# A change to a kernel

A Trainium2 kernel in Tile for eight cores. Each change is traced through the code before it is run; then its result is given, and at the end why.

## The inputs

From the reference program:

~~~python
kernel_name = 'mk_seq_postln_d1_jaxref_r8_08e32f'
~~~

The reference program's inputs, by name, type and shape, before any split over the cores:

~~~text
L0_attn_input_feature: bfloat16 [32, 256, 128]
L0_attn_Wq: bfloat16 [128, 128]
L0_attn_bq: bfloat16 [128]
L0_attn_Wk: bfloat16 [128, 128]
L0_attn_bk: bfloat16 [128]
L0_attn_Wv: bfloat16 [128, 128]
L0_attn_bv: bfloat16 [128]
L0_attn_Wfb: bfloat16 [256, 128]
L0_attn_bfb: bfloat16 [128]
L0_attn_Wo: bfloat16 [128, 128]
L0_attn_bo: bfloat16 [128]
L0_attn_g1: bfloat16 [128]
L0_attn_b1: bfloat16 [128]
L0_attn_g2: bfloat16 [128]
L0_attn_b2: bfloat16 [128]
L0_ffn_gate_w: bfloat16 [8, 128]
L0_ffn_w1: bfloat16 [8, 128, 128]
L0_ffn_w2: bfloat16 [8, 128, 128]
L0_ffn_w3: bfloat16 [8, 128, 128]
L0_ffn_w1s: bfloat16 [1, 128, 128]
L0_ffn_w2s: bfloat16 [1, 128, 128]
L0_ffn_w3s: bfloat16 [1, 128, 128]
~~~

## The kernel

This version passes the check below. Lines that stand in the diff are not repeated here, as marked.

~~~python
import numpy as np
import ml_dtypes
# ... lines 3 to 8 stand in the diff
BF = mybir.dt.bfloat16
F32 = mybir.dt.float32
SHARD = ("core_a", "core_b", "hbm")
def input_shard_spec():
    return {"L0_attn_input_feature": (SHARD, None, None)}
def _constants():
    ident = np.eye(128)
    zsel = np.zeros((128, 240))
    bsel = np.zeros((128, 8, 128))
    for ch in range(128):
        zsel[ch, 112 + ch // 8] = 1.0
        for c in range(8):
            bsel[16 * c + ch // 8, c, ch] = 1.0
    return (
# ... lines 23 to 28 stand in the diff
class Plan:
# ... lines 30 to 36 stand in the diff
            assert r in self.writer, r
        for a in after:
# ... lines 39 to 45 stand in the diff
    def order(self):
        ops, n = self.ops, len(self.ops)
        succ = [[] for _ in range(n)]
        for i, o in enumerate(ops):
            for d in o["deps"]:
                succ[d].append(i)
        tail = [0.0] * n
        for i in range(n - 1, -1, -1):
            tail[i] = min(c for _, c in ops[i]["eng"]) + self.CROSS + max((tail[s] for s in succ[i]), default=0.0)
        bank_of = {}
        for o in ops:
            for kind, key in o["opens"]:
                bank_of[key] = kind
        users = {k: set() for k in bank_of}
        for i, o in enumerate(ops):
            for r in o["reads"] + o["writes"]:
                k = r.split("/")[0]
# ... lines 63 to 68 stand in the diff
            best = None
            for i in left:
                o = ops[i]
                if any(d not in end for d in o["deps"]):
                    continue
                need, ok, bank_t = {}, True, 0.0
                for kind, _ in o["opens"]:
                    need[kind] = need.get(kind, 0) + 1
                for kind, c in need.items():
                    if len(free[kind]) < c:
                        ok = False
                        break
                    bank_t = max(bank_t, sorted(free[kind])[c - 1] + self.CROSS)
                if not ok:
                    continue
                cand = None
                for e, c in o["eng"]:
# ... lines 86 to 91 stand in the diff
                if best is None or key < best[0]:
                    best = (key, i, cand)
            assert best is not None, "no operation can start"
            _, i, (t, e, c) = best
            o = ops[i]
# ... lines 97 to 102 stand in the diff
            for r in {r.split("/")[0] for r in o["reads"] + o["writes"]}:
                if r in users:
                    users[r].discard(i)
                    if not users[r]:
                        free[bank_of[r]].append(max(end[j] for j in range(n) if j in end and any(q.split("/")[0] == r for q in ops[j]["reads"] + ops[j]["writes"])))
                        del users[r]
        res.sort()
        self.length = max(end.values())
        return [(i, e) for _, _, i, e in res]
def kernel(tc, ins, outs):
    nc = tc.nc
    A = {k.split("_", 2)[2]: v for k, v in ins.items()}
    x_in = A["input_feature"]
    out = outs[0]
    ca, cb = _constants()
    ca_d = nc.inline_tensor(ca, "const_a")
    cb_d = nc.inline_tensor(cb, "const_b")
    V, S, G, T, Y = nc.vector, nc.scalar, nc.gpsimd, nc.tensor, nc.sync
    ENG = {"V": V, "S": S, "G": G, "T": T, "Y": Y}
    with tc.sbuf_pool(name="const", bufs=1) as cp, tc.sbuf_pool(name="work", bufs=4) as wp, \
            tc.psum_pool(name="ps", bufs=1) as pp:
        P = Plan({"bk": 6, "tb": 2})
        x_sb = cp.tile([128, 8, 128], BF, name="x_sb")
# ... lines 126 to 132 stand in the diff
        cB = cp.tile([128, 8, 128], BF, name="cB")
        wo = cp.tile([128, 128], BF, name="wo")
        w1 = cp.tile([128, 9, 128], BF, name="w1")
        w2 = cp.tile([128, 9, 128], BF, name="w2")
# ... lines 137 to 151 stand in the diff
            vT = cp.tile([128, 258], BF, name=f"vT{b}")
            F = cp.tile([128, 3, 258], BF, name=f"F{b}")
            G.memset(kT[:, 0:258:257], 0.0)
            G.memset(vT[:, 0:258:257], 0.0)
            G.memset(F[:, 1:3, 0:258:257], 0.0)
            kTs.append(kT); vTs.append(vT); Fs.append(F)
        for i, n in enumerate(["g2", "b2", "bfb", "bo"]):
            G.dma_start(out=rowb[i : i + 1, :], in_=A[n][:].unsqueeze(0))
# ... lines 160 to 182 stand in the diff
        w2c = cp.tile([128, 9, 128], BF, name="w2c")
        t = {}
        def sb(key, shape, dtype=BF, name=None):
            t[key] = wp.tile(shape, dtype, name=name or key.rstrip("0123456789"))
            return t[key]
        def bank(key):
            t[key] = pp.tile([128, 512], F32, name="bk", bufs=6)
            return t[key]
# ... lines 191 to 204 stand in the diff
        P.op([("T", 0.05)], f, ["rowb", "cA"], ["cb_ps"], [("tb", "cb_ps")])
        P.op([("V", 0.075)], lambda _: V.tensor_copy(out=colb[:], in_=t["cb_ps"][:, 0:12]), ["cb_ps"], ["colb"])
        P.op([("V", 0.075)], lambda _: V.tensor_copy(out=col2[:], in_=t["cb_ps"][:, 0:2]), ["cb_ps"], ["col2"])
        def centre(w, wc, lo, n, wk, key):
            sm = cp.tile([128, n], F32, name=key + "_sm")
            P.op([("V", 0.07 + 0.135 * n)], lambda _: V.tensor_reduce(out=sm[:], in_=w[:, lo : lo + n, :], axis=AX.X, op=OP.add), [wk], [key + "s"])
# ... lines 211 to 223 stand in the diff
                if mul is None:
                    G.tensor_scalar(out=ve[:], in0=src(), scalar1=eps, scalar2=None, op0=OP.add)
                else:
                    G.tensor_scalar(out=ve[:], in0=src(), scalar1=mul, scalar2=eps, op0=OP.mult, op1=OP.add)
            P.op([("G", 0.18)], f1, reads, [key + "ve"])
# ... lines 229 to 239 stand in the diff
                        sb(key + "st", [128, 2, 6], F32), sb(key + "mv", [128, 2, 2], F32)
                    V.bn_stats(out=t[key + "st"][:, i, :], in_=src())
                P.op([("V", 0.2)], f1, [key + "in"] + ([key + "st0"] if i else []), [key + f"st{i}"])
                P.op([("V", 0.075)], lambda _: V.bn_aggr(out=t[key + "mv"][:, i, :], in_=t[key + "st"][:, i, :]), [key + f"st{i}"], [key + f"mv{i}"])
            L = k("l")
# ... lines 245 to 251 stand in the diff
                        sb(k("z"), [128, 2, 128])
                    V.tensor_scalar(out=t[k("z")][:, i, :], in0=x_sb[:, 2 * b + i, :], scalar1=t[L + "mv"][:, i, 0:1],
                                    scalar2=t[L + "rs"][:, i : i + 1], op0=OP.subtract, op1=OP.mult)
                P.op([("V", 0.223)], f1, [L + "rs"] + ([k("z0_")] if i else []), [k(f"z{i}_")])
            def f1(_):
                tp = tbank(k("zt"))
                for i in range(2):
                    T.transpose(tp[:, i * 128 : i * 128 + 128], t[k("z")][:, i, :], ident)
            P.op([("T", 0.2)], f1, [k("z0_"), k("z1_")], [k("zt")], [("tb", k("zt"))])
# ... lines 261 to 267 stand in the diff
                    T.matmul(p[:, 256 * i : 256 * i + 256], lhsT=wqkv[:, i, :], rhs=t[k("xT")][:], start=True, stop=True)
            P.op([("T", 0.4)], f1, [k("xT"), "wqkv"], [k("qk")], [("bk", k("qk"))])
# ... lines 270 to 278 stand in the diff
                for c in range(8):
                    T.matmul(sc, lhsT=zsel[:, 112 - 16 * c : 240 - 16 * c], rhs=t[k("pr")][:, :, 32 * c : 32 * c + 32], start=(c == 0), stop=(c == 7))
            P.op([("T", 0.6)], f1, [k("pr")], [k("sc")], [("bk", k("sc"))])
# ... lines 282 to 291 stand in the diff
                for c in range(8):
                    T.matmul(pa[:, :, 32 * c : 32 * c + 32], lhsT=cB[:, c, :], rhs=t[k("p")][:, 0:2, :], start=True, stop=True, skip_group_check=True)
                    T.matmul(pc[:, 32 * c : 32 * c + 32], lhsT=cB[:, c, :], rhs=t[k("p")][:, 2, :], start=True, stop=True, skip_group_check=True)
            P.op([("T", 0.7)], f1, [k("p"), "cB"], [k("pa"), k("pc")], [("bk", k("pa")), ("bk", k("pc"))])
            P.op([("S", 0.1)], lambda _: S.mul(F[:, 0, 0:258:257], vT[:, 1:257:255], 1.0 / 3.0), [k("vT")], [k("Fe")])
            P.op([("V", 0.602)], lambda _: V.tensor_tensor(out=F[:, 0:2, 1:257], in0=t[k("pa")][:].rearrange("p (j n) -> p j n", j=2), in1=_windows(vT, 2, 256), op=OP.mult), [k("pa"), k("vT")], [k("Fa")])
            P.op([("V", 0.335)], lambda _: V.tensor_tensor(out=F[:, 2, 1:257], in0=t[k("pc")][:, 0:256], in1=vT[:, 2:258], op=OP.mult), [k("pc"), k("vT")], [k("Fc")])
            def f1(_):
                o_ps = bank(k("o"))
                for i in range(2):
                    mm = [(t[k("xT")][:, i:256:2], cen), (bfb_b, cen)]
                    for j in range(3):
                        mm.append((F[:, j, i : i + 255 : 2], wfc[:, 0, :]))
                        mm.append((F[:, j, i + 2 : i + 257 : 2], wfc[:, 1, :]))
                    for q, (l, r) in enumerate(mm):
                        T.matmul(o_ps[:, i * 128 : i * 128 + 128], lhsT=l, rhs=r, start=(q == 0), stop=(q == len(mm) - 1), skip_group_check=True)
            P.op([("T", 1.7)], f1, [k("xT"), "colb", k("Fa"), k("Fc"), k("Fe"), "wfc"], [k("o")], [("bk", k("o"))])
            N = k("n")
            for i in range(2):
                def f1(_, i=i):
                    if i == 0:
# ... lines 313 to 319 stand in the diff
                tp = tbank(k("yt"))
                for i in range(2):
                    T.transpose(tp[:, i * 128 : i * 128 + 128], t[k("y")][:, i, :], ident)
            P.op([("T", 0.2)], f1, [k("y")], [k("yt")], [("tb", k("yt"))])
            P.op([("S", 0.45)], lambda _: S.activation(out=sb(k("yT"), [128, 256])[:], in_=t[k("yt")][:, 0:256], func=AF.Identity, bias=b2, scale=g2), [k("yt"), "col2"], [k("yT")])
            def f1(_):
                a_ps = bank(k("a"))
                for i in range(2):
                    o = a_ps[:, i * 128 : i * 128 + 128]
                    T.matmul(o, lhsT=t[k("yT")][:, i * 128 : i * 128 + 128], rhs=wo[:], start=True, stop=False, skip_group_check=True)
                    T.matmul(o, lhsT=bo_b, rhs=ident, start=False, stop=True, skip_group_check=True)
            P.op([("T", 0.4)], f1, [k("yT"), "wo", "colb"], [k("a")], [("bk", k("a"))])
# ... lines 332 to 338 stand in the diff
                def f1(_, i=i):
                    if i == 0:
                        sb(M + "st", [128, 2, 6], F32), sb(M + "mv", [128, 2, 2], F32)
                    V.bn_stats(out=t[M + "st"][:, i, :], in_=t[k("r")][:, i, :])
                P.op([("V", 0.2)], f1, [k("r")] + ([M + "st0"] if i else []), [M + f"st{i}"])
                P.op([("V", 0.075)], lambda _, i=i: V.bn_aggr(out=t[M + "mv"][:, i, :], in_=t[M + "st"][:, i, :]), [M + f"st{i}"], [M + f"mv{i}"])
            pow_rstd(lambda: t[M + "mv"][:, :, 1], 2, None, 1e-5, M, [M + "mv0", M + "mv1"])
            for i in range(2):
                P.op([("V", 0.223)], lambda _, i=i: V.tensor_scalar(out=x1_sb[:, 2 * b + i, :], in0=t[k("r")][:, i, :], scalar1=t[M + "mv"][:, i, 0:1],
                                                                    scalar2=t[M + "rs"][:, i : i + 1], op0=OP.subtract, op1=OP.mult), [M + "rs", k("r")], [k(f"x1{i}_")])
            def f1(_):
                tp = tbank(k("xt"))
                for i in range(2):
                    T.transpose(tp[:, i * 128 : i * 128 + 128], x1_sb[:, 2 * b + i, :], ident)
            P.op([("T", 0.2)], f1, [k("x10_"), k("x11_")], [k("xt")], [("tb", k("xt"))])
            def f1(e):
                o, i = x1T[:, 256 * b : 256 * b + 256], t[k("xt")][:, 0:256]
                S.copy(out=o, in_=i) if e == "S" else V.tensor_copy(out=o, in_=i)
            P.op([("S", 0.264), ("V", 0.2)], f1, [k("xt")], [k("x1T")])
        def router(c):
            C = str(c)
            k = lambda s: "r" + s + C
            xs = [f"x1T{2 * c}", f"x1T{2 * c + 1}"]
            def f1(_):
                lg = bank(k("lg"))
                for i in range(4):
                    T.matmul(lg[:, 8 * i : 8 * i + 8], lhsT=x1T[:, c * 512 + i * 128 : c * 512 + i * 128 + 128], rhs=colb[:, 4:12], start=True, stop=True, skip_group_check=True)
            P.op([("T", 0.2)], f1, xs + ["colb"], [k("lg")], [("bk", k("lg"))])
            lg = lambda: t[k("lg")][:, 0:32].rearrange("p (t e) -> p t e", t=4)
            def f1(_):
                mx = sb(k("mx"), [128, 4, 8], F32)
                for i in range(4):
                    V.max(out=mx[:, i, :], in_=lg()[:, i, :])
# ... lines 372 to 381 stand in the diff
            P.op([("V", 0.1)], lambda _: V.tensor_tensor(out=sb(k("s"), [128, 8, 4])[:].rearrange("p e t -> p t e"), in0=t[k("em")][:], in1=t[k("zi")][:].unsqueeze(2).to_broadcast([128, 4, 8]), op=OP.mult), [k("em"), k("zi")], [k("s")])
            P.op([("T", 0.1)], lambda _: T.transpose(tbank(k("st"))[0:32, 0:128], t[k("s")][:].rearrange("p e t -> p (e t)"), ident), [k("s")], [k("st")], [("tb", k("st"))])
            P.op([("V", 0.13)], lambda _: V.tensor_copy(out=sb(k("sT"), [32, 128])[:], in_=t[k("st")][0:32, 0:128]), [k("st")], [k("sT")])
            sd = tc.dram_tile([32, 128], BF, name=f"sd{c}")
            sbc = cp.tile([128, 8, 512], BF, name=f"sb{c}")
            P.op([("Y", 2.0)], lambda _: Y.dma_start(out=sd[:, :], in_=t[k("sT")][:]), [k("sT")], [k("sd")])
            for q in range(2):
                P.op([("Y" if q == 0 else "Y2", 3.3)], lambda _, q=q: Y.dma_start(
                    out=sbc[:, 4 * q : 4 * q + 4, :],
                    in_=sd[16 * q : 16 * q + 16, :].rearrange("a p -> (a p)").unsqueeze(0).to_broadcast([128, 2048])), [k("sd")], [k(f"sb{q}_")])
            return sbc
        def phase2(c, sbc):
            C = str(c)
            xs = [f"x1T{2 * c}", f"x1T{2 * c + 1}"]
            xc = x1T[:, c * 512 : c * 512 + 512]
            ac = "acc" + C
            def f1(_):
                acc = bank(ac)
                for i in range(4):
                    T.matmul(acc[:, i * 128 : i * 128 + 128], lhsT=x1T[:, c * 512 + i * 128 : c * 512 + i * 128 + 128], rhs=cen, start=(i == 0), stop=False, skip_group_check=True)
            prev = P.op([("T", 0.3)], f1, xs, [ac + "/8"], [("bk", ac)])
            P.writer[ac] = prev
            for n, e in enumerate((8, 0, 1, 2, 3, 4, 5, 6, 7)):
                k = lambda s, e=e: s + C + "e" + str(e)
                if e == 8:
                    xk = xs
                    xe = lambda: xc
                else:
                    xk = [k("xe")]
                    xe = lambda k=k: t[k("xe")][:]
# ... lines 412 to 418 stand in the diff
                def f1(_, k=k, e=e, xe=xe):
                    T.matmul(bank(k("B"))[:], lhsT=w3[:, e, :], rhs=xe(), start=True, stop=True)
                P.op([("T", 0.3)], f1, xk + ["w3"], [k("B")], [("bk", k("B"))])
# ... lines 422 to 428 stand in the diff
                P.op([("V", 0.6)], f1, [k("B"), k("sa")], [k("h")])
                def f1(_, k=k, e=e):
# ... lines 431 to 465 stand in the diff
~~~

## The check

Each version is built for the chip and then run in the instruction-level simulator with its race detector on. The run must end, and the outputs must be finite and agree with the reference within bounds. A version can fail by a data race, a semaphore race, a deadlock, NaN or inf, wrong values, a read of memory that it has not written, or a refusal by the build. The simulator fills memory that was never written with NaN and refuses most reads of bytes that still belong to an earlier tile. Tile gives a tile its slot at its first write; tiles of one tag take their slots in the order in which the code first writes them, while other ready work may be reordered; a deadlock over slots is found when the kernel is built.

## Change 1, to the kernel above

~~~diff
--- before.py
+++ after.py
@@ -3,6 +3,7 @@
 import concourse.bass as bass
 import concourse.tile as tile
 from concourse import mybir
+from concourse.libnrt import PhysicalAddress, get_dma_mask_from_physical, logical_to_physical_core_id
 AF = mybir.ActivationFunctionType
 OP = mybir.AluOpType
 AX = mybir.AxisListType
@@ -23,6 +24,16 @@
         np.concatenate([ident, ident - 1.0 / 128.0, zsel], 1).astype(ml_dtypes.bfloat16),
         bsel.reshape(128, 1024).astype(ml_dtypes.bfloat16),
     )
+def _routes(node):
+    phys = [logical_to_physical_core_id(lg, node, trn_type="TRN2") for lg in range(128)]
+    masks = [get_dma_mask_from_physical(p, phys[lg - lg % 8]) for lg, p in enumerate(phys)]
+    res = {}
+    for lg, p in enumerate(phys):
+        first = lg - lg % 8
+        root = PhysicalAddress.from_phys(phys[first])
+        total = sum(bin(m).count("1") for m in masks[first : first + 8])
+        res[p] = (lg % 8, root.rid, root.pnc, masks[lg], total)
+    return res
 def _windows(t, n, count):
     a = t[:]
     return bass.AP(tensor=a.tensor, offset=a.offset, ap=[list(a.ap[0]), [1, n], [1, count]])
@@ -30,7 +41,7 @@
     SAME, CROSS = 0.12, 0.19
     def __init__(self, banks):
         self.ops, self.writer, self.readers, self.cap = [], {}, {}, banks
-    def op(self, engines, fn, reads=(), writes=(), opens=(), ready=0.0, after=(), prio=0.0):
+    def op(self, engines, fn, reads=(), writes=(), opens=(), ready=0.0, after=(), prio=0.0, tbl=None):
         i = len(self.ops)
         deps = {self.writer[r] for r in reads if r in self.writer}
         for r in reads:
@@ -39,7 +50,7 @@
             deps |= set(a) if isinstance(a, (list, set, tuple)) else {a}
         for w in writes:
             self.writer[w] = i
-        self.ops.append(dict(eng=engines, fn=fn, deps=deps, reads=list(reads), opens=list(opens), ready=ready, prio=prio, writes=list(writes)))
+        self.ops.append(dict(eng=engines, fn=fn, deps=deps, reads=list(reads), opens=list(opens), ready=ready, prio=prio, writes=list(writes), tbl=tbl))
         for r in list(reads) + list(writes):
             self.readers.setdefault(r, []).append(i)
         return i
@@ -63,6 +74,7 @@
                 if k in users:
                     users[k].add(i)
         free = {k: [0.0] * c for k, c in self.cap.items()}
+        cur_tbl = "E"
         end, engine_of, t_eng = {}, {}, {}
         left, res = set(range(n)), []
         while left:
@@ -86,6 +98,8 @@
                     t = max(o["ready"], bank_t, t_eng.get(e, 0.0))
                     for d in o["deps"]:
                         t = max(t, end[d] + (self.SAME if engine_of[d] == e else self.CROSS))
+                    if o["tbl"] not in (None, cur_tbl):
+                        c += 1.28
                     if cand is None or t + c < cand[0] + cand[2]:
                         cand = (t, e, c)
                 key = (round(cand[0] / 0.15), -(tail[i] + o["prio"]), i)
@@ -97,6 +111,7 @@
             for kind, _ in o["opens"]:
                 free[kind].remove(min(free[kind]))
             end[i], engine_of[i] = t + c, e
+            cur_tbl = o["tbl"] or cur_tbl
             t_eng[e] = t + c
             left.discard(i)
             res.append((t, len(res), i, e))
@@ -126,7 +141,8 @@
         xr = x_in[:, :, :].rearrange("b (p t) d -> p b t d", t=2)
         xv = x_sb[:].rearrange("p (b t) d -> p b t d", t=2)
         cA = cp.tile([128, 496], BF, name="cA")
-        rowa = cp.tile([5, 128], BF, name="rowa")
+        rowa = cp.tile([2, 128], BF, name="rowa")
+        rowc = cp.tile([3, 128], BF, name="rowc")
         rowb = cp.tile([12, 128], BF, name="rowb")
         wqkv = cp.tile([128, 3, 128], BF, name="wqkv")
         wfb = cp.tile([128, 2, 128], BF, name="wfb")
@@ -137,15 +153,15 @@
         w3 = cp.tile([128, 9, 128], BF, name="w3")
         Y.dma_start(out=xv[:, 0], in_=xr[:, 0])
         S.dma_start(out=cA[:], in_=ca_d[:, :])
-        for i, n in enumerate(["g1", "b1"]):
-            S.dma_start(out=rowa[i : i + 1, :], in_=A[n][:].unsqueeze(0))
+        S.dma_start(out=rowa[0:1, :], in_=A["g1"][:].unsqueeze(0))
         S.preload_act_table_set("natural_log_exp_and_others")
         mhalf = cp.tile([128, 8], F32, name="mhalf")
         eps6 = cp.tile([128, 1], F32, name="eps6")
         kTs, vTs, Fs = [], [], []
+        G.dma_start(out=rowa[1:2, :], in_=A["b1"][:].unsqueeze(0))
         G.memset(eps6[:], 1e-6)
         for i, n in enumerate(["bq", "bk", "bv"]):
-            G.dma_start(out=rowa[2 + i : 3 + i, :], in_=A[n][:].unsqueeze(0))
+            G.dma_start(out=rowc[i : i + 1, :], in_=A[n][:].unsqueeze(0))
         G.memset(mhalf[:], -0.5)
         for b in range(4):
             kT = cp.tile([128, 258], BF, name=f"kT{b}")
@@ -160,23 +176,26 @@
         G.dma_start(out=rowb[4:12, :], in_=A["gate_w"][:, :])
         for i, n in enumerate(["Wq", "Wk", "Wv"]):
             Y.dma_start(out=wqkv[:, i, :], in_=A[n][:, :])
-        Y.dma_start(out=xv[:, 1], in_=xr[:, 1])
-        Y.dma_start(out=xv[:, 2:4], in_=xr[:, 2:4])
+        Y.dma_start(out=xv[:, 1:4], in_=xr[:, 1:4])
+        Y.dma_start(out=w2[:, 0:8, :], in_=A["w2"][:, :, :].rearrange("e p d -> p e d"))
         Y.dma_start(out=cB[:], in_=cb_d[:, :].rearrange("p (c d) -> p c d", c=8))
         Y.dma_start(out=wfb[:], in_=A["Wfb"][:, :].rearrange("(s p) d -> p s d", p=128))
         Y.dma_start(out=wo[:], in_=A["Wo"][:, :])
-        for w, n in ((w2, "w2"), (w1, "w1"), (w3, "w3")):
+        Y.dma_start(out=w2[:, 8, :], in_=A["w2s"][0, :, :])
+        for w, n in ((w1, "w1"), (w3, "w3")):
             Y.dma_start(out=w[:, 0:8, :], in_=A[n][:, :, :].rearrange("e p d -> p e d"))
             Y.dma_start(out=w[:, 8, :], in_=A[n + "s"][0, :, :])
         ident, cen, zsel = cA[:, 0:128], cA[:, 128:256], cA[:, 256:496]
         x1_sb = cp.tile([128, 8, 128], BF, name="x1_sb")
         x1T = cp.tile([128, 1024], BF, name="x1T")
         y_sb = cp.tile([128, 8, 128], BF, name="y_sb")
-        every = cp.tile([128, 8, 1024], BF, name="every")
-        cola = cp.tile([128, 5], F32, name="cola")
+        land = [cp.tile([128, 8, 256 * n], BF, name=f"land{i}") for i, n in enumerate((2, 1, 1))]
+        cola = cp.tile([128, 2], F32, name="cola")
+        colc = cp.tile([128, 3], F32, name="colc")
         colb = cp.tile([128, 12], BF, name="colb")
         col2 = cp.tile([128, 2], F32, name="col2")
-        g1, b1, bq, bk, bv = (cola[:, i : i + 1] for i in range(5))
+        g1, b1 = cola[:, 0:1], cola[:, 1:2]
+        bq, bk, bv = (colc[:, i : i + 1] for i in range(3))
         g2, b2 = col2[:, 0:1], col2[:, 1:2]
         bfb_b, bo_b = colb[:, 2:3].to_broadcast([128, 128]), colb[:, 3:4].to_broadcast([128, 128])
         wfc = cp.tile([128, 2, 128], BF, name="wfc")
@@ -191,14 +210,16 @@
         def tbank(key):
             t[key] = pp.tile([128, 512], BF, name="tb", bufs=2)
             return t[key]
-        for k, r in (("x0", 2.3), ("x1", 4.6), ("x2", 5.2), ("x3", 5.2), ("cA", 2.6), ("rowa", 4.6), ("wqkv", 4.5), ("cB", 6.5),
-                     ("wfb", 6.5), ("wo", 7.0), ("w2", 9.0), ("w1", 11.0), ("w3", 13.0), ("rowb", 7.5)):
+        for k, r in (("x0", 2.3), ("x1", 5.3), ("x2", 5.3), ("x3", 5.3), ("cA", 2.9), ("rowa", 3.8), ("rowc", 5.5), ("wqkv", 4.3), ("cB", 8.0),
+                     ("wfb", 8.5), ("wo", 9.0), ("w2", 7.0), ("w2s", 9.2), ("w1", 10.5), ("w3", 12.3), ("rowb", 8.0)):
             P.op([("D" + k, 0.0)], None, writes=[k], ready=r)
-        def f(_):
-            tp = tbank("ca_ps")
-            T.transpose(tp[:, 0:5], rowa[:], ident[0:5, 0:5])
-        P.op([("T", 0.05)], f, ["rowa", "cA"], ["ca_ps"], [("tb", "ca_ps")])
-        P.op([("V", 0.075)], lambda _: V.tensor_copy(out=cola[:], in_=t["ca_ps"][:, 0:5]), ["ca_ps"], ["cola"])
+        def row_cols(row, n, cols, key):
+            def f(_):
+                T.transpose(tbank(key + "_ps")[:, 0:n], row[:], ident[0:n, 0:n])
+            P.op([("T", 0.05)], f, [key, "cA"], [key + "_ps"], [("tb", key + "_ps")])
+            P.op([("V", 0.075), ("S", 0.08)], lambda e: (S.copy if e == "S" else V.tensor_copy)(out=cols[:], in_=t[key + "_ps"][:, 0:n]), [key + "_ps"], ["c" + key])
+        row_cols(rowa, 2, cola, "rowa")
+        row_cols(rowc, 3, colc, "rowc")
         def f(_):
             tp = tbank("cb_ps")
             T.transpose(tp[:, 0:12], rowb[:], ident[0:12, 0:12])
@@ -211,13 +232,13 @@
             P.op([("G", 0.18)], lambda _: G.tensor_scalar(out=sm[:], in0=sm[:], scalar1=1.0 / 128.0, scalar2=None, op0=OP.mult), [key + "s"], [key + "m"])
             P.op([("G", 0.1 + 0.24 * n)], lambda _: G.tensor_tensor(out=wc[:, lo : lo + n, :], in0=w[:, lo : lo + n, :], in1=sm[:].unsqueeze(2).to_broadcast([128, n, 128]), op=OP.subtract), [key + "m"], [key])
         centre(wfb, wfc, 0, 2, "wfb", "wfc")
-        def act_rstd(src, n, mul, key, reads):
+        def act_rstd(src, n, mul, key, reads, after=()):
             def f1(_):
                 S.activation(out=sb(key + "ln", [128, n], F32)[:], in_=src(), func=AF.Ln, bias=eps6[:], scale=mul)
-            a = P.op([("S", 0.19)], f1, reads, [key + "ln"])
+            a = P.op([("S", 0.19)], f1, reads, [key + "ln"], after=after, tbl="E")
             def f2(_):
                 S.activation(out=sb(key + "rs", [128, n], F32)[:], in_=t[key + "ln"][:], func=AF.Exp, scale=-0.5)
-            return [a, P.op([("S", 0.095)], f2, [key + "ln"], [key + "rs"])]
+            return [a, P.op([("S", 0.095)], f2, [key + "ln"], [key + "rs"], tbl="E")]
         def pow_rstd(src, n, mul, eps, key, reads):
             def f1(_):
                 ve = sb(key + "ve", [128, n], F32)
@@ -229,11 +250,12 @@
             def f2(_):
                 G.tensor_tensor(out=sb(key + "rs", [128, n], F32)[:], in0=t[key + "ve"][:], in1=mhalf[:, 0:n], op=OP.pow)
             P.op([("G", 0.34 + 0.16 * n)], f2, [key + "ve"], [key + "rs"])
-        exps, gelus, tanhs = [], [], []
+        exps, gelus, tanhs = ([], []), ([], []), []
         def phase1(b):
             B = str(b)
             kT, vT, F = kTs[b], vTs[b], Fs[b]
             k = lambda s: s + B
+            hold = [gelus[0]] if b >= 2 else []
             def bn(src, key, i):
                 def f1(_):
                     if i == 0:
@@ -245,7 +267,7 @@
             P.writer[L + "in"] = P.writer["x" + B]
             for i in range(2):
                 bn(lambda i=i: x_sb[:, 2 * b + i, :], L, i)
-            exps.extend(act_rstd(lambda: t[L + "mv"][:, :, 1], 2, 1.0, L, [L + "mv0", L + "mv1"]))
+            exps[b // 2].extend(act_rstd(lambda: t[L + "mv"][:, :, 1], 2, 1.0, L, [L + "mv0", L + "mv1"]))
             for i in range(2):
                 def f1(_, i=i):
                     if i == 0:
@@ -261,7 +283,7 @@
             def f1(_):
                 S.activation(out=sb(k("xT"), [128, 256])[:].rearrange("c (p t) -> c t p", t=2),
                              in_=t[k("zt")][:, 0:256].rearrange("c (t p) -> c t p", t=2), func=AF.Identity, bias=b1, scale=g1)
-            P.op([("S", 0.45)], f1, [k("zt"), "cola"], [k("xT")])
+            P.op([("S", 0.45)], f1, [k("zt"), "crowa"], [k("xT")])
             def f1(_):
                 p = bank(k("qk"))
                 for i in range(2):
@@ -270,9 +292,9 @@
             def f1(_):
                 T.matmul(bank(k("vp"))[:, 0:256], lhsT=wqkv[:, 2, :], rhs=t[k("xT")][:], start=True, stop=True)
             P.op([("T", 0.2)], f1, [k("xT"), "wqkv"], [k("vp")], [("bk", k("vp"))])
-            P.op([("S", 0.36)], lambda _: S.activation(out=sb(k("qT"), [128, 256])[:], in_=t[k("qk")][:, 0:256], func=AF.Identity, bias=bq), [k("qk")], [k("qT")])
-            P.op([("S", 0.36)], lambda _: S.activation(out=kT[:, 1:257], in_=t[k("qk")][:, 256:512], func=AF.Identity, bias=bk), [k("qk")], [k("kT")])
-            P.op([("S", 0.36)], lambda _: S.activation(out=vT[:, 1:257], in_=t[k("vp")][:, 0:256], func=AF.Identity, bias=bv), [k("vp")], [k("vT")])
+            P.op([("S", 0.36)], lambda _: S.activation(out=sb(k("qT"), [128, 256])[:], in_=t[k("qk")][:, 0:256], func=AF.Identity, bias=bq), [k("qk"), "crowc"], [k("qT")])
+            P.op([("S", 0.36)], lambda _: S.activation(out=kT[:, 1:257], in_=t[k("qk")][:, 256:512], func=AF.Identity, bias=bk), [k("qk"), "crowc"], [k("kT")])
+            P.op([("S", 0.36)], lambda _: S.activation(out=vT[:, 1:257], in_=t[k("vp")][:, 0:256], func=AF.Identity, bias=bv), [k("vp"), "crowc"], [k("vT")])
             P.op([("V", 0.47)], lambda _: V.tensor_tensor(out=sb(k("pr"), [128, 3, 256])[:], in0=t[k("qT")][:].unsqueeze(1).to_broadcast([128, 3, 256]), in1=_windows(kT, 3, 256), op=OP.mult), [k("qT"), k("kT")], [k("pr")])
             def f1(_):
                 sc = bank(k("sc"))[:, 0:96].rearrange("p (j n) -> p j n", j=3)
@@ -282,10 +304,17 @@
             scv = lambda: t[k("sc")][:, 0:96].rearrange("p (j n) -> p j n", j=3)
             P.op([("V", 0.165)], lambda _: V.tensor_reduce(out=sb(k("m"), [128, 32], F32)[:], in_=scv().rearrange("p j n -> p n j"), axis=AX.X, op=OP.max), [k("sc")], [k("m")])
             P.op([("V", 0.169)], lambda _: V.tensor_tensor(out=sb(k("d"), [128, 3, 32], F32)[:], in0=scv(), in1=t[k("m")][:].unsqueeze(1).to_broadcast([128, 3, 32]), op=OP.subtract), [k("m"), k("sc")], [k("d")])
-            exps.append(P.op([("S", 0.173)], lambda _: S.activation(out=sb(k("e"), [128, 3, 32], F32)[:], in_=t[k("d")][:], func=AF.Exp, scale=float(1.0 / np.sqrt(8.0))), [k("d")], [k("e")]))
-            P.op([("V", 0.169)], lambda _: V.tensor_reduce(out=sb(k("zs"), [128, 32], F32)[:], in_=t[k("e")][:].rearrange("p j n -> p n j"), axis=AX.X, op=OP.add), [k("e")], [k("zs")])
+            exps[b // 2].append(P.op([("S", 0.173)], lambda _: S.activation(out=sb(k("e"), [128, 3, 32], F32)[:], in_=t[k("d")][:], func=AF.Exp, scale=float(1.0 / np.sqrt(8.0))), [k("d")], [k("e")], after=hold, tbl="E"))
+            def f1(g):
+                zs = sb(k("zs"), [128, 32], F32)
+                if g == "V":
+                    V.tensor_reduce(out=zs[:], in_=t[k("e")][:].rearrange("p j n -> p n j"), axis=AX.X, op=OP.add)
+                else:
+                    G.tensor_tensor(out=zs[:], in0=t[k("e")][:, 0, :], in1=t[k("e")][:, 1, :], op=OP.add)
+                    G.tensor_tensor(out=zs[:], in0=zs[:], in1=t[k("e")][:, 2, :], op=OP.add)
+            P.op([("V", 0.169), ("G", 0.32)], f1, [k("e")], [k("zs")])
             P.op([("V", 0.269)], lambda _: V.reciprocal(out=sb(k("zr"), [128, 32], F32)[:], in_=t[k("zs")][:]), [k("zs")], [k("zr")])
-            P.op([("V", 0.169)], lambda _: V.tensor_tensor(out=sb(k("p"), [128, 3, 32])[:], in0=t[k("e")][:], in1=t[k("zr")][:].unsqueeze(1).to_broadcast([128, 3, 32]), op=OP.mult), [k("zr"), k("e")], [k("p")])
+            P.op([("V", 0.169), ("G", 0.26)], lambda g: ENG[g].tensor_tensor(out=sb(k("p"), [128, 3, 32])[:], in0=t[k("e")][:], in1=t[k("zr")][:].unsqueeze(1).to_broadcast([128, 3, 32]), op=OP.mult), [k("zr"), k("e")], [k("p")])
             def f1(_):
                 pa = bank(k("pa"))[:].rearrange("p (j n) -> p j n", j=2)
                 pc = bank(k("pc"))
@@ -313,7 +342,7 @@
                         sb(N + "ss", [128, 2], F32)
                     S.activation(out=sb(N + "junk", [128, 128], BF, "junk")[:], in_=t[k("o")][:, i * 128 : i * 128 + 128], func=AF.Square, accum_out=t[N + "ss"][:, i : i + 1])
                 P.op([("S", 0.25)], f1, [k("o")] + ([N + "ss0"] if i else []), [N + f"ss{i}"])
-            exps.extend(act_rstd(lambda: t[N + "ss"][:], 2, 1.0 / 128.0, N, [N + "ss0", N + "ss1"]))
+            exps[b // 2].extend(act_rstd(lambda: t[N + "ss"][:], 2, 1.0 / 128.0, N, [N + "ss0", N + "ss1"], hold))
             P.op([("V", 0.335)], lambda _: V.tensor_tensor(out=sb(k("y"), [128, 2, 128])[:], in0=t[k("o")][:, 0:256].rearrange("p (t d) -> p t d", t=2),
                                                            in1=t[N + "rs"][:].unsqueeze(2).to_broadcast([128, 2, 128]), op=OP.mult), [k("o"), N + "rs"], [k("y")])
             def f1(_):
@@ -332,7 +361,7 @@
         def phase1b(b):
             B = str(b)
             k = lambda s: s + B
-            gelus.append(P.op([("S", 0.264)], lambda _: S.activation(out=sb(k("g"), [128, 2, 128])[:], in_=t[k("a")][:, 0:256].rearrange("p (t d) -> p t d", t=2), func=AF.Gelu), [k("a")], [k("g")], after=[exps]))
+            gelus[b // 2].append(P.op([("S", 0.264)], lambda _: S.activation(out=sb(k("g"), [128, 2, 128])[:], in_=t[k("a")][:, 0:256].rearrange("p (t d) -> p t d", t=2), func=AF.Gelu), [k("a")], [k("g")], after=[exps[0]] + ([exps[1]] if b >= 2 else []), tbl="G"))
             P.op([("V", 0.2)], lambda _: V.tensor_tensor(out=sb(k("r"), [128, 2, 128])[:], in0=t[k("g")][:], in1=x_sb[:, 2 * b : 2 * b + 2, :], op=OP.add), [k("g")], [k("r")])
             M = k("h")
             for i in range(2):
@@ -372,10 +401,15 @@
             P.op([("V", 0.3)], f1, [k("lg")], [k("mx")])
             P.op([("V", 0.1)], lambda _: V.tensor_tensor(out=sb(k("dl"), [128, 4, 8], F32)[:], in0=lg(), in1=t[k("mx")][:, :, 0:1].to_broadcast([128, 4, 8]), op=OP.subtract), [k("mx"), k("lg")], [k("dl")])
             P.op([("V", 0.1)], lambda _: V.tensor_tensor(out=sb(k("mk"), [128, 4, 8], F32)[:], in0=lg(), in1=t[k("mx")][:, :, 1:2].to_broadcast([128, 4, 8]), op=OP.is_ge), [k("mx"), k("lg")], [k("mk")])
-            tanhs.append(P.op([("S", 0.12)], lambda _: S.activation(out=sb(k("th"), [128, 4, 8], F32)[:], in_=t[k("dl")][:], func=AF.Tanh, scale=0.5), [k("dl")], [k("th")], after=[exps]))
-            P.op([("V", 0.085)], lambda _: V.tensor_scalar(out=sb(k("dn"), [128, 4, 8], F32)[:], in0=t[k("th")][:], scalar1=-1.0, scalar2=1.0, op0=OP.mult, op1=OP.add), [k("th")], [k("dn")])
-            P.op([("V", 0.269)], lambda _: V.reciprocal(out=sb(k("di"), [128, 4, 8], F32)[:], in_=t[k("dn")][:]), [k("dn")], [k("di")])
-            P.op([("V", 0.1)], lambda _: V.scalar_tensor_tensor(out=sb(k("el"), [128, 4, 8], F32)[:], in0=t[k("th")][:], scalar=1.0, in1=t[k("di")][:], op0=OP.add, op1=OP.mult), [k("di"), k("th")], [k("el")])
+            def sigm():
+                P.op([("V", 0.085)], lambda _: V.tensor_scalar(out=sb(k("dn"), [128, 4, 8], F32)[:], in0=t[k("th")][:], scalar1=-1.0, scalar2=1.0, op0=OP.mult, op1=OP.add), [k("th")], [k("dn")])
+                P.op([("V", 0.269)], lambda _: V.reciprocal(out=sb(k("di"), [128, 4, 8], F32)[:], in_=t[k("dn")][:]), [k("dn")], [k("di")])
+                P.op([("V", 0.1)], lambda _: V.scalar_tensor_tensor(out=sb(k("el"), [128, 4, 8], F32)[:], in0=t[k("th")][:], scalar=1.0, in1=t[k("di")][:], op0=OP.add, op1=OP.mult), [k("di"), k("th")], [k("el")])
+            if c == 0:
+                exps[1].append(P.op([("S", 0.12)], lambda _: S.activation(out=sb(k("el"), [128, 4, 8], F32)[:], in_=t[k("dl")][:], func=AF.Exp), [k("dl")], [k("el")], after=[gelus[0]], tbl="E"))
+            else:
+                tanhs.append(P.op([("S", 0.12)], lambda _: S.activation(out=sb(k("th"), [128, 4, 8], F32)[:], in_=t[k("dl")][:], func=AF.Tanh, scale=0.5), [k("dl")], [k("th")], after=[exps[0], exps[1]]))
+                sigm()
             P.op([("V", 0.1)], lambda _: V.tensor_reduce(out=sb(k("zl"), [128, 4], F32)[:], in_=t[k("el")][:], axis=AX.X, op=OP.add), [k("el")], [k("zl")])
             P.op([("V", 0.09)], lambda _: V.reciprocal(out=sb(k("zi"), [128, 4], F32)[:], in_=t[k("zl")][:]), [k("zl")], [k("zi")])
             P.op([("V", 0.1)], lambda _: V.tensor_tensor(out=sb(k("em"), [128, 4, 8], F32)[:], in0=t[k("el")][:], in1=t[k("mk")][:], op=OP.mult), [k("el"), k("mk")], [k("em")])
@@ -412,7 +446,7 @@
                     def f1(g, k=k, e=e):
                         t[k("xe")] = wp.tile([128, 512], BF, name="xe", bufs=16)
                         ENG[g].tensor_tensor(out=t[k("xe")][:], in0=sbc[:, e, :], in1=xc, op=OP.mult)
-                    P.op([("V", 0.335), ("G", 0.95)], f1, [f"rsb{e // 4}_{C}"] if False else ["rsb%d_%s" % (e // 4, C)] + xs, [k("xe")])
+                    P.op([("V", 0.335), ("G", 1.1)], f1, [f"rsb{e // 4}_{C}"] if False else ["rsb%d_%s" % (e // 4, C)] + xs, [k("xe")])
                 def f1(_, k=k, e=e, xe=xe):
                     T.matmul(bank(k("A"))[:], lhsT=w1[:, e, :], rhs=xe(), start=True, stop=True)
                 P.op([("T", 0.3)], f1, xk + ["w1"], [k("A")], [("bk", k("A"))])
@@ -422,7 +456,7 @@
                 def f1(_, k=k):
                     t[k("sa")] = wp.tile([128, 512], BF, name="sa", bufs=18)
                     S.activation(out=t[k("sa")][:], in_=t[k("A")][:], func=AF.Silu)
-                P.op([("S", 0.478)], f1, [k("A")], [k("sa")], after=[exps, gelus, tanhs])
+                P.op([("S", 0.478)], f1, [k("A")], [k("sa")], after=[exps[0], exps[1], gelus[0], gelus[1]], tbl="S")
                 def f1(_, k=k):
                     t[k("h")] = wp.tile([128, 512], BF, name="h", bufs=18)
                     V.tensor_tensor(out=t[k("h")][:], in0=t[k("B")][:], in1=t[k("sa")][:], op=OP.mult)
@@ -431,35 +465,52 @@
                     for i in range(4):
                         T.matmul(t[ac][:, i * 128 : i * 128 + 128], lhsT=t[k("h")][:, i * 128 : i * 128 + 128], rhs=w2c[:, e, :], start=False, stop=(e == 7), skip_group_check=True)
                 prev = P.op([("T", 0.35)], f1, [k("h"), "w2c0", "w2c1", "w2c2", ac], [ac + f"/{e}"], after=[prev])
-            for i in range(4):
-                def f1(_, i=i):
-                    if i == 0:
-                        sb("f" + C + "ss", [128, 4], F32)
-                    S.activation(out=sb("f" + C + "junk", [128, 128], BF, "junk")[:], in_=t[ac][:, i * 128 : i * 128 + 128], func=AF.Square, accum_out=t["f" + C + "ss"][:, i : i + 1])
-                P.op([("S", 0.25)], f1, [ac] + ([f"f{C}ss0"] if i else []), [f"f{C}ss{i}"], after=[prev])
-            pow_rstd(lambda: t["f" + C + "ss"][:], 4, 1.0 / 128.0, 1e-5, "f" + C, [f"f{C}ss{i}" for i in range(4)])
-            P.op([("V", 0.6)], lambda _: V.tensor_tensor(out=y_sb[:, 4 * c : 4 * c + 4, :], in0=t[ac][:].rearrange("p (t d) -> p t d", t=4),
-                                                         in1=t[f"f{C}rs"][:].unsqueeze(2).to_broadcast([128, 4, 128]), op=OP.mult), [ac, f"f{C}rs"], ["yout" + C])
-        for b in range(4):
+            for h in range(2):
+                H = f"f{C}{h}_"
+                for i in range(2):
+                    def f1(_, i=i, h=h, H=H):
+                        if i == 0:
+                            sb(H + "ss", [128, 2], F32, "fss")
+                        S.activation(out=sb(H + "junk", [128, 128], BF, "junk")[:], in_=t[ac][:, h * 256 + i * 128 : h * 256 + i * 128 + 128], func=AF.Square, accum_out=t[H + "ss"][:, i : i + 1])
+                    P.op([("S", 0.25)], f1, [ac] + ([H + "ss0"] if i else []), [H + f"ss{i}"], after=[prev])
+                pow_rstd(lambda H=H: t[H + "ss"][:], 2, 1.0 / 128.0, 1e-5, H, [H + "ss0", H + "ss1"])
+                P.op([("V", 0.335)], lambda _, h=h, H=H: V.tensor_tensor(out=y_sb[:, 4 * c + 2 * h : 4 * c + 2 * h + 2, :], in0=t[ac][:, h * 256 : h * 256 + 256].rearrange("p (t d) -> p t d", t=2),
+                                                               in1=t[H + "rs"][:].unsqueeze(2).to_broadcast([128, 2, 128]), op=OP.mult), [ac, H + "rs"], [f"yout{2 * c + h}"])
+        def send(i, first, n, reads):
+            src = y_sb[:, 2 * first : 2 * first + 2 * n, :].rearrange("p t d -> p (t d)")
+            def f1(_):
+                for arm in tc.SwitchCoreId([mybir.EngineType.Pool], n=256):
+                    rank, rid, pnc, mask, total = routes[arm.node_id_4 & 1][int(arm) % 128]
+                    cc.remote_dma(land[i][:, rank, :], src, remote_sem=cc.sems[i], pid=pnc, routing_id=rid, dma_engine_mask=mask)
+                    if rank == 0:
+                        cc.wait_inc(cc.sems[i], total, acquire=[land[i][:]])
+            P.op([("G", 0.4)], f1, reads, [f"sent{i}"])
+            def f1(_):
+                o_r = out[:, :, :].rearrange("(r b) (p t) d -> p r b t d", r=8, t=2)
+                for q in range(n):
+                    Y.dma_start(out=o_r[:, :, first + q].rearrange("p r t d -> p r (t d)"), in_=land[i][:, :, 256 * q : 256 * q + 256])
+            P.op([("Y", 3.0)], f1, [f"sent{i}"], [f"stored{i}"])
+        for b in range(2):
             phase1(b)
-        for b in range(4):
+        for b in range(2):
             phase1b(b)
+        for b in range(2, 4):
+            phase1(b)
         for q in range(3):
-            centre(w2, w2c, 3 * q, 3, "w2", f"w2c{q}")
-        sbcs = [router(c) for c in range(2)]
+            centre(w2, w2c, 3 * q, 3, "w2" if q < 2 else "w2s", f"w2c{q}")
+        sbcs = [router(0)]
+        for b in range(2, 4):
+            phase1b(b)
+        sbcs.append(router(1))
         for c in range(2):
             phase2(c, sbcs[c])
+        send(0, 0, 2, ["yout0", "yout1"])
+        send(1, 2, 1, ["yout2"])
+        send(2, 3, 1, ["yout3"])
+        routes = [_routes(0), _routes(1)]
         order = P.order()
-        with tc.manual_schedule(engines={mybir.EngineType.PE, mybir.EngineType.Activation, mybir.EngineType.DVE, mybir.EngineType.Pool, mybir.EngineType.SP}):
-            for i, e in order:
-                if P.ops[i]["fn"] is not None:
-                    P.ops[i]["fn"](e)
-        ysf = y_sb[:].rearrange("p t d -> p (t d)")
-        with tc.collective(replica_groups=[list(range(8))], shared_outs=[every[:]], sems=1) as cc:
-            (recv,) = cc.sems
-            cc.remote_dma_broadcast_einops(every[:], ysf, remote_sem=recv, repeat="R p f -> S p R f")
-            cc.wait_inc(recv, 16, acquire=[every[:]])
-        o_r = out[:, :, :].rearrange("(r b) (p t) d -> p r b t d", r=8, t=2)
-        ev = every[:].rearrange("p r (b t d) -> p r b t d", d=128, t=2)
-        for r in range(8):
-            (Y if r % 2 else S).dma_start(out=o_r[:, r], in_=ev[:, r])
+        with tc.collective(replica_groups=[list(range(8))], shared_outs=[l[:] for l in land], sems=3) as cc:
+            with tc.manual_schedule(engines={mybir.EngineType.PE, mybir.EngineType.Activation, mybir.EngineType.DVE, mybir.EngineType.Pool, mybir.EngineType.SP}):
+                for i, e in order:
+                    if P.ops[i]["fn"] is not None:
+                        P.ops[i]["fn"](e)
~~~

### Trace

1. Hunks in order.
   - An import and `_routes`, a table from physical core id to (rank, root routing id, root core, mask, total).
   - `Plan` gains `tbl` and `cur_tbl`, costs only.
   - `rowa` splits into `rowa` [2,128] and `rowc` [3,128]; `cola` into `cola` and `colc`.
   - DMAs are reordered; the `w2` load moves up and `w2[:, 8, :]` follows later under the key "w2s".
   - `every` [128,8,1024] becomes three `land` tiles of 512, 256 and 256 columns.
   - `exps` and `gelus` split into halves; `hold` is added.
   - `zs` and `p` may run on GpSimd.
   - Router 0 uses `Exp` in place of `Tanh`.
   - The Silu list loses `tanhs`.
   - The final norm is split into halves `h`.
   - `send` sits inside the plan, with three semaphores, `SwitchCoreId`, and a wait only at `rank == 0`.
   - The collective now encloses the manual schedule.

2. Bias rows. `T.transpose(tbank(key + "_ps")[:, 0:n], row[:], ident[0:n, 0:n])` runs with n=2 and n=3. rowa row 0 comes from S ("g1") and row 1 from G ("b1"); rowc rows 0..2 come from G (bq, bk, bv). For n=3 the PSUM page says an odd 2-byte transpose zeroes the half-word after the last element. That is column 3 of the same tile, and the copy reads only `[:, 0:n]`. The readers wait on "crowa" and "crowc", which `"c" + key` writes. Both rows are written before they are read.

3. Weights. `centre(w2, w2c, 6, 3, "w2s", ...)` reads planes 6, 7 and 8. Planes 6 and 7 come under "w2" (7.0), plane 8 under "w2s" (9.2). The plan names only "w2s", but Tile tracks the actual bytes of both DMAs, so the order is real. `xv[:, 1:4]` covers x1..x3, the same bytes as the two removed loads.

4. Could the new after-lists form a cycle? Calls run phase1(0,1), phase1b(0,1), phase1(2,3), router(0), phase1b(2,3), router(1). Gelu 0 and 1 follow `exps[0]`. At phase1(2), `gelus[0]` already holds two entries, so e2, n2, e3 and n3 follow them. Router 0's Exp follows `gelus[0]` and joins `exps[1]`. Gelu 2 and 3 follow `exps[1]`, complete by then. Every edge points to an earlier index, so there is no dependency cycle.

5. PSUM slots against those edges. "bk" has 6. Silu waits for `gelus[1]`, so banks taken early by phase2(0) stay held. Once x1T0 and x1T1 exist, acc0, A0e8 and B0e8 can open: 3 banks. With a2 held that makes 4, leaving 2 for pa3 and pc3, which free before o3. lg0 frees after dl and mk without any Gelu. A0e0 needs `sbc`, reached only after DMAs modelled at 2.0 and 3.3 µs behind router 0. If those came before o3, banks could run out and `assert best is not None` would trip. By the modelled costs e2 and e3 start right after `gelus[0]`, and pa, F and o take about 3 to 5 µs more, while `sbc` needs x1T, the router chain and 5.3 µs of DMA. The order favours progress, with a margin that cannot be computed exactly.

6. GpSimd arms. `G.tensor_tensor(out=zs[:], in0=t[k("e")][:, 0, :], ...)` uses F32 SBUF tiles only, and `p` uses SBUF tiles too. No PSUM operand reaches GpSimd. The second add reads `zs` in the same partitions that the first wrote, so one core owns both.

7. Router 0: Exp(dl) against (1+th)/(1-th) with th = tanh(dl/2). These are equal, and dl ≤ 0, so the values are bounded. `el` is [128,4,8] in both arms. The loss of `tanhs` from Silu's list affects only table switches; the ScalarE page says the compiler puts in the loads.

8. Final halves. c=0,h=0 reads acc columns 0..255 and writes y_sb 0:2; c=0,h=1 reads 256..511 and writes 2:4; c=1,h=1 writes 6:8. The names yout0..yout3 agree. V may read half 0 while S squares half 1, in one bank. The PSUM page calls that a collision even at disjoint columns, but Tile serializes same-bank accesses of two engines within a tensor. Tag "fss" has four tiles for `bufs=4`; "junk" tiles have no reader, so their slots return.

9. Shapes of `send`. send(0,0,2): y_sb[:, 0:4] gives 512 columns, and land[0][:, rank, :] has 512. send(1,2,1): y_sb[:, 4:6], 256 against 256. send(2,3,1): y_sb[:, 6:8], 256. The stores use q=0,1 for land[0], writing batches 0 and 1 of every r; the others write batches 2 and 3. The output is covered once. The three land tiles sum to 8 × 1024 columns, the size of `every`.

10. Semaphores. Each `cc.sems[i]` receives one transfer per rank and has one wait. `total` sums the mask bits of the eight ranks, including the root's own. The removed wait was 16 for eight senders, two each, so a count of one per engine bit agrees in form. Different sends use different semaphores, so increments of one cannot satisfy another's wait. The DMA page's warning about a shared partial count does not apply, since the wait takes the full sum.

11. Hang over the wait? The root's Pool stops at send 0 until the others send. Non-roots never wait and need nothing from the root's compute, so the wait ends. `routes` and `cc` are bound before the closures run.

12. Non-root cores. `if rank == 0:` means ranks 1..7 wait for nothing, and every remote write goes to the root. Their `Y.dma_start(... in_=land[i]...)` still runs, so they store `land` bytes that nobody sent them. If every core's output were judged, this would give NaN or an unwritten read. The root's copy is complete and ordered by `acquire=[land[i][:]]`. The printed lines do not show which core's output is compared. The Trainium skill does not say either.

13. Weighing. No cycle, illegal operand, bank race or semaphore mix was found. Two open risks remain: non-root stores of unreceived `land` (step 12), the larger one, and the bank margin in step 5. The routing is built deliberately round one root per group of eight, consistent with an output taken from that root. The riskiest new access is the root's store from `land`, closed by `cc.wait_inc(cc.sems[i], total, acquire=[land[i][:]])`. The forecast is a pass, with moderate confidence.

Verdict before the run: it passes the check (chance of passing: 60 in 100).

### Result

The version read memory that it had not written, or went out of bounds.

~~~text
concourse.bass_interp.WorkerFailure: Worker process crashed during simulation: 2 (exit code 1), 4 (exit code 1), 8 (exit code 1)
Worker 2 raised RuntimeError: Attempt to read data for sbuf tensor land0_172 (id: 35) accessed memory that's uninitialized
(The other workers' errors are in this exception's `raised`, and on stderr.)
~~~

## Trying a fix

Step 12 found this: worker 2's uninitialized `land0_172` is `land[0]`, read by the unconditional stores of `send(0, 0, 2, ...)` on a core that is not the root. Workers 4 and 8 likely match. All three sends need delivery and an acquire on every storing core.

~~~diff
--- before.py
+++ after.py
@@ -480,9 +480,6 @@
             src = y_sb[:, 2 * first : 2 * first + 2 * n, :].rearrange("p t d -> p (t d)")
             def f1(_):
-                for arm in tc.SwitchCoreId([mybir.EngineType.Pool], n=256):
-                    rank, rid, pnc, mask, total = routes[arm.node_id_4 & 1][int(arm) % 128]
-                    cc.remote_dma(land[i][:, rank, :], src, remote_sem=cc.sems[i], pid=pnc, routing_id=rid, dma_engine_mask=mask)
-                    if rank == 0:
-                        cc.wait_inc(cc.sems[i], total, acquire=[land[i][:]])
+                cc.remote_dma_broadcast_einops(land[i][:], src, remote_sem=cc.sems[i], repeat="R p f -> S p R f")
+                cc.wait_inc(cc.sems[i], 16, acquire=[land[i][:]])
             P.op([("G", 0.4)], f1, reads, [f"sent{i}"])
             def f1(_):
@@ -508,5 +505,4 @@
         send(1, 2, 1, ["yout2"])
         send(2, 3, 1, ["yout3"])
-        routes = [_routes(0), _routes(1)]
         order = P.order()
         with tc.collective(replica_groups=[list(range(8))], shared_outs=[l[:] for l in land], sems=3) as cc:
~~~

Every core now receives eight slices per `land` tile. Eight senders add 2 each, so 16 covers them, and `acquire` holds the stores until then. Three tiles keep three separate semaphores, and the early split sends remain. The shapes match the form of the earlier broadcast. The main new risk is a broadcast inside `manual_schedule`, which no printed version has built; a fault in the split norm or the reordered phases could also have been hidden. A pass is likelier than not. Chance of passing: 74 in 100.

The patched version passed the check.

The pass confirms that every `land` byte read by the stores is delivered first on the simulated cores; the patched version was not run on a chip. The patch cures the fault and keeps the three early sends, but gives up the root-only routing: each send again goes to all eight cores. The run does not show which outputs are judged. `_routes` and its import are now dead code to remove.

## Why change 1 failed

The check refuses a `dma_start`'s read of unwritten SBUF memory on any simulated core. `cc.wait_inc` delivers no data: with the wait under `if rank == 0`, the join pads the count on the other seven cores, which leaves their stores free to run. In the original kernel `cc.remote_dma_broadcast_einops` filled `every` on each core, and an unconditional wait of 16 protected the stores. On a chip the failing version would likely store leftover bytes there (not run).

The trace in hindsight. Step 12 reached the fault, then made the outcome depend on which core's output is compared. That was the wrong test, since the refusal of an unwritten read does not depend on whether that output is judged. The unguarded `Y.dma_start` beside `if rank == 0:` settled this before the run. Step 13 set it aside as an open risk on the strength of a deliberate-looking design, and named the root's store, which its acquire ordered, as the riskiest access.

Step 11 is also false in its mechanism, though its conclusion that the wait ends holds. "The root's Pool stops at send 0" does not happen, because this `cc.wait_inc` holds no engine; the later accesses of `land[i]` wait. "Non-roots never wait", like step 12's "ranks 1..7 wait for nothing", ignores the padding at the join: their stores wait for a count that the join itself fills, with no data behind it.

The second worry, step 5's bank margin, did not come about: the failing version was built and simulated, and the patched version changes the bodies of the send operations, not the reads, writes or costs that the plan orders.

To carry over. When a broadcast to all cores becomes a send to one root, check every later read of the landing buffer on the cores that receive nothing. The simulator refuses most unwritten reads there, a `dma_start`'s among them, even if that core's output is not judged.
